# Start-up of the projection phase: constants built inside the projection block, split weight loads, later value-weight preparation, and moved chunk loads and statistics

A Trainium2 kernel in raw Bass, reviewed for correctness before it was run.

## The reference

~~~python
import numpy as np
import jax
import jax.numpy as jnp
def _softmax(x, axis=-1):
    return jax.nn.softmax(x, axis=axis)
def _gelu(x):
    return jax.nn.gelu(x, approximate=True)
def _silu(x):
    return jax.nn.silu(x)
def _sigmoid(x):
    return jax.nn.sigmoid(x)
def _layernorm(x, axis=-1, eps=1e-05):
    m = jnp.mean(x, axis=axis, keepdims=True)
    v = jnp.var(x, axis=axis, keepdims=True)
    return (x - m) / jnp.sqrt(v + eps)
def _scatter_add(tgt, idx, src, axis=0):
    return tgt.at[idx].add(src)
def _segment_sum(src, seg, n):
    return jax.ops.segment_sum(src, seg, n)
kernel_name = 'mk_seq_preln_d1_jaxref_r4_7a21b0'
def setup_inputs(seed: int=0):
    np.random.seed(seed)
    _w = jnp.asarray
    def _L0_attn_setup():
        import jax, jax.numpy as jnp
        import numpy as np
        N_EMBD = 256
        N_HEAD = 16
        HEAD = N_EMBD // N_HEAD
        key = jax.random.key(seed)
        ks = jax.random.split(key, 6)
        B, S = (4, 512)
        scale = 1.0 / np.sqrt(N_EMBD)
        return {'x': jax.random.normal(ks[0], (B, S, N_EMBD), dtype=jnp.float32), 'Wq': jax.random.normal(ks[1], (N_EMBD, N_EMBD), dtype=jnp.float32) * scale, 'Wk': jax.random.normal(ks[2], (N_EMBD, N_EMBD), dtype=jnp.float32) * scale, 'Wv': jax.random.normal(ks[3], (N_EMBD, N_EMBD), dtype=jnp.float32) * scale, 'Wo': jax.random.normal(ks[4], (N_EMBD, N_EMBD), dtype=jnp.float32) * scale, 'bo': jnp.zeros((N_EMBD,), dtype=jnp.float32)}
    _L0_attn_in = _L0_attn_setup()
    def _L0_ffn_setup():
        import jax, jax.numpy as jnp
        import numpy as np
        INT8_MAX = 127.0
        def _absmax_scale(x, axes):
            amax = jnp.max(jnp.abs(x), axis=axes, keepdims=True)
            return jnp.maximum(amax, 1e-12) / INT8_MAX
        key = jax.random.key(seed)
        k1, k2 = jax.random.split(key)
        lhs = jax.random.normal(k1, (4, 2048, 256), dtype=jnp.float32)
        rhs = jax.random.normal(k2, (256, 256), dtype=jnp.float32)
        return {'lhs': lhs, 'rhs': rhs}
    _L0_ffn_in = _L0_ffn_setup()
    _d = {'L0_attn_x': _L0_attn_in['x'], 'L0_attn_Wq': _L0_attn_in['Wq'], 'L0_attn_Wk': _L0_attn_in['Wk'], 'L0_attn_Wv': _L0_attn_in['Wv'], 'L0_attn_Wo': _L0_attn_in['Wo'], 'L0_attn_bo': _L0_attn_in['bo'], 'L0_ffn_rhs': _L0_ffn_in['rhs']}
    _x0 = _d['L0_attn_x']
    _d['L0_attn_x'] = jax.random.normal(jax.random.fold_in(jax.random.key(seed), 1), (4, 2048, 256), dtype=_x0.dtype)
    del _x0
    return _d
def reference(L0_attn_x, L0_attn_Wq, L0_attn_Wk, L0_attn_Wv, L0_attn_Wo, L0_attn_bo, L0_ffn_rhs):
    def _L0_attn_ref(x, Wq, Wk, Wv, Wo, bo):
        import jax, jax.numpy as jnp
        import numpy as np
        N_EMBD = 256
        N_HEAD = 16
        HEAD = N_EMBD // N_HEAD
        B, S, _ = x.shape
        def split_heads(t):
            return t.reshape(B, S, N_HEAD, HEAD).transpose(0, 2, 1, 3)
        q = split_heads(x @ Wq)
        k = split_heads(x @ Wk)
        v = split_heads(x @ Wv)
        scores = jnp.einsum('bhqd,bhkd->bhqk', q, k) * HEAD ** (-0.5)
        causal = jnp.tril(jnp.ones((S, S), dtype=bool))
        scores = jnp.where(causal, scores, -jnp.inf)
        weights = jax.nn.softmax(scores, axis=-1)
        out = jnp.einsum('bhqk,bhkd->bhqd', weights, v)
        out = out.transpose(0, 2, 1, 3).reshape(B, S, N_EMBD)
        return out @ Wo + bo
    def _L0_ffn_ref(lhs, rhs):
        import jax, jax.numpy as jnp
        import numpy as np
        INT8_MAX = 127.0
        def _absmax_scale(x, axes):
            amax = jnp.max(jnp.abs(x), axis=axes, keepdims=True)
            return jnp.maximum(amax, 1e-12) / INT8_MAX
        lhs_scale = _absmax_scale(lhs, (2,))
        rhs_scale = _absmax_scale(rhs, (0,))
        q_lhs = jnp.clip(jnp.round(lhs / lhs_scale), -INT8_MAX, INT8_MAX).astype(jnp.int8)
        q_rhs = jnp.clip(jnp.round(rhs / rhs_scale), -INT8_MAX, INT8_MAX).astype(jnp.int8)
        acc = jax.lax.dot_general(q_lhs, q_rhs, (((2,), (0,)), ((), ())), preferred_element_type=jnp.int32)
        return acc.astype(jnp.float32) * lhs_scale * rhs_scale
    x = L0_attn_x
    x = x + _L0_attn_ref(_layernorm(x, axis=-1), L0_attn_Wq, L0_attn_Wk, L0_attn_Wv, L0_attn_Wo, L0_attn_bo)
    x = x + _L0_ffn_ref(_layernorm(x, axis=-1), L0_ffn_rhs)
    return x
_drawn_inputs = setup_inputs
def setup_inputs(seed=0):
    import zlib
    import numpy as np
    out = dict(_drawn_inputs(seed))
    spreads = {'L0_attn_bo': (0.0, 0.1)}
    factors = {}
    for name, (base, spread) in spreads.items():
        noise = np.random.default_rng([zlib.crc32(name.encode()), seed]).standard_normal(out[name].shape)
        drawn = base * np.exp(spread * noise) if base else spread * noise
        out[name] = jnp.asarray(drawn.astype(out[name].dtype))
    for name, factor in factors.items():
        out[name] = (out[name] * factor).astype(out[name].dtype)
    return out
~~~

## The kernel before

This version passed the check below.

Parts that the change does not touch are left out, as marked.

~~~python
import concourse.bass as bass
from concourse import mybir
from contextlib import ExitStack
F32 = mybir.dt.float32
F16 = mybir.dt.float16
BF16 = mybir.dt.bfloat16
I32 = mybir.dt.int32
ALU = mybir.AluOpType
ACT = mybir.ActivationFunctionType
AX = mybir.AxisListType
B, S, D = 4, 2048, 256
H, DH = 16, 16
P = 128
CH = 512
NCH = S // CH
NC = B * NCH
TPC = CH // P
KC = D // P
G = 4
NG = H // G
ITS = B * NG
NT = S // P
VW = 288
VS = DH + 1
HROWS = 3 * DH
MPARTS = 2
SROWS = HROWS + MPARTS
HALF = 64
PARTS = 3
NEG = -3.0e38
EPS = 1e-5
MAGIC = 12582912.0
SCALE = float(DH) ** -0.5
WBOUND = 16.0
ONE = 32768.0
EXPONENT = 0x7F800000
TERMS = ((0, 0), (1, 0), (0, 1))
# ... lines 38 to 44 left out
STEPS = steps_of_iteration()
NSTEP = len(STEPS)
WIDE = [sum(n for _, _, n in parts) for _, parts in STEPS]
ON_DIAGONAL = [0, 1, 3, 2]
LAG = 3
PRING = 4
# ... lines 51 to 64 left out
KINDS = kinds_of_iteration()
DIAG = [([(0, 3, 0)], [384]), ([(1, 3, 0)], [384]), ([(0, 1, 0), (1, 1, 256)], [128, 384]),
# ... lines 67 to 76 left out
TURNS, TAIL = order_of_turns()
BEGUN = TAIL[0] + 1 + 12
RING = 3
ENDS = [k for k in range(NSTEP) if k + 1 == NSTEP or STEPS[k + 1][0] != STEPS[k][0]]
VALUES = [value_blocks(k) for k in range(NSTEP)]
BEFORE = (
# ... lines 83 to 92 left out
AHEAD = 9
# ... lines 94 to 99 left out
BLOCKS = [(k, block) for k in range(NSTEP) for block in range(len(VALUES[k]))]
BEHIND_SCORES = sum(len(VALUES[k]) for k in range(NSTEP - LAG, NSTEP))
# ... lines 102 to 109 left out
def build(nc, x, Wq, Wk, Wv, Wo, bo, Wf, out):
    x_t = x.rearrange("b s d -> (b s) d")
    out_t = out.rearrange("b s d -> (b s) d")
    def dram(name, shape, dt):
        return nc.dram_tensor(name, shape, dt, kind="Internal").ap()
# ... lines 115 to 118 left out
    with ExitStack() as ctx:
        PS = ctx.enter_context(nc.psum_tensor("psum", [P, 8, 512], F32))
        identf = ctx.enter_context(nc.sbuf_tensor("identf", [P, P], F32))
        identb = ctx.enter_context(nc.sbuf_tensor("identb", [P, P], BF16))
        identh = ctx.enter_context(nc.sbuf_tensor("identh", [P, P], F16))
        maskid = ctx.enter_context(nc.sbuf_tensor("maskid", [P, 2, P], BF16))
        mask = ctx.enter_context(nc.sbuf_tensor("mask", [P, 2, P], BF16))
        eps = ctx.enter_context(nc.sbuf_tensor("eps", [P, 1], F32))
        scale = ctx.enter_context(nc.sbuf_tensor("score_scale", [P, 1], F32))
        F = last_phase_buffers(nc, ctx)
        F.vback = ctx.enter_context(nc.sbuf_tensor("f_vback", [P, KC], F32))
        constants(nc, identf, identb, identh, maskid, mask, eps)
        with ExitStack() as inner:
            A = attention_buffers(nc, inner)
            M = max_pass_buffers(nc, inner)
            project(nc, x_t, Wq, Wk, Wv, qk_d, PS, identf, identh, maskid, mask, eps, scale, A, M, F)
            attend(nc, x_t, qk_d, u_d, r_d, o_d, out_t, PS, identf, identb, identh, maskid, mask, eps, scale, Wo, bo, Wf, A, M, F)
class Attention:
    pass
def attention_buffers(nc, ctx):
    A = Attention()
    A.Q = [ctx.enter_context(nc.sbuf_tensor(f"Q{p}", [P, 2, S], F16)) for p in range(2)]
    A.K = [ctx.enter_context(nc.sbuf_tensor(f"K{p}", [P, 2, S], F16)) for p in range(2)]
    A.V = ctx.enter_context(nc.sbuf_tensor("V", [P, B * NT, VW], F32))
    A.chunk_in = [[ctx.enter_context(nc.semaphore(f"chunk_in{p}{c}")) for c in range(NCH)] for p in range(2)]
    A.stored = [ctx.enter_context(nc.semaphore(f"stored{s}")) for s in range(2)]
    A.STORES = 16 * 2 * 2 * KC
    A.LOADS = 8
    return A
def load_attention(sp, A, qk_d, it, c):
    p = it % 2
    cols = slice(c * CH, (c + 1) * CH)
# ... lines 151 to 169 left out
def max_pass_buffers(nc, ctx):
    M = MaxPass()
    M.pmax = ctx.enter_context(nc.sbuf_tensor("pmax", [P, 2, 2, NT, 4], F32))
    M.pblk = ctx.enter_context(nc.sbuf_tensor("pblk", [P, 2, 2, NCH, 4], F32))
    M.negm = ctx.enter_context(nc.sbuf_tensor("negm", [P, G * NT], F32))
    M.mparts = ctx.enter_context(nc.sbuf_tensor("mparts", [P, MPARTS, G * NT], F16))
    M.mT = ctx.enter_context(nc.sbuf_tensor("mT", [P, P], F16))
    M.mx_ready = ctx.enter_context(nc.semaphore("mx_ready"))
    M.mx_free = ctx.enter_context(nc.semaphore("mx_free"))
    M.comb = ctx.enter_context(nc.semaphore("comb"))
    M.mp_ready = ctx.enter_context(nc.semaphore("mp_ready"))
    M.mT_ready = ctx.enter_context(nc.semaphore("mT_ready"))
    M.mrows_in = ctx.enter_context(nc.semaphore("mrows_in"))
# ... lines 183 to 186 left out
    return M
def max_turn_on_pe(nc, pe, n, PS, A, M, identh, maskid, mask):
    Q, K, mx_ready, mx_free, MB = A.Q, A.K, M.mx_ready, M.mx_free, M.MB
    def max_bank(it, kind, half, bank):
# ... lines 191 to 221 left out
    if kind is None:
        pe.wait_ge(M.mp_ready, it + 1)
        nc.tensor.transpose(PS[:, at, :].bitcast(F16)[:, 0:P],
                            M.mparts[:].rearrange("p x q -> p (x q)"), identh[:]).then_inc(mx_ready, 1)
        return
    for c in chunks_of(kind) - M.arrived[it]:
# ... lines 228 to 232 left out
def combine_maxima(nc, dve, it, M):
# ... lines 234 to 240 left out
    nc.vector.tensor_reduce(negm[:], pmax[:].rearrange("p f h q j -> p (f h q) j"), axis=AX.X, op=ALU.max,
                            negate=True).then_inc(comb, 1)
    dve.wait_ge(comb, it * COMB + 2)
    nc.vector.tensor_scalar(mparts[:, 0, :], negm[:], 1.0 / ONE, None, ALU.mult).then_inc(comb, 1)
# ... lines 245 to 247 left out
def take_maxima(nc, dve, it, PS, M):
# ... lines 249 to 251 left out
    dve.wait_ge(M.mx_ready, n + 1)
    nc.vector.tensor_copy(M.mT[:], PS[:, M.MB + 2 * (n % 2), :].bitcast(F16)[:, 0:P]).then_inc(M.mx_free, 1)
    dve.wait_ge(M.mx_free, n + 1)
    dve.sem_inc(M.mT_ready, 1)
# ... lines 256 to 279 left out
def last_phase_buffers(nc, ctx):
    def sb(name, shape, dt=F32):
        return ctx.enter_context(nc.sbuf_tensor("f_" + name, shape, dt))
    F = LastPhase()
# ... lines 284 to 291 left out
    F.x_in = [ctx.enter_context(nc.semaphore(f"f_x_in{s}")) for s in range(4)]
    F.group_u, F.group_r = (F.rs[s][:].rearrange("p k n -> p (k n)") for s in range(2))
    F.group_in, F.group_ready, F.group_out = (ctx.enter_context(nc.semaphore(n)) for n in
# ... lines 295 to 299 left out
ORDER = list(range(NC - NCH)) + list(reversed(range(NC - NCH, NC)))
WHOLE = ITS - NG
READY = NC - NCH
UNITS, DELAY, UNDER = 6, 3, 14
PERIODS = NC + DELAY + 2
ADDED = 0
INSIDE, BEHIND = (0, 1, 2, 3, 4, 5), (1, 5, 0, 2, 3, 4)
# ... lines 307 to 309 left out
def load_heads(sp, F, u_d, r_d, j, o, first, heads):
    s, b, c = j % 4, ORDER[j] // NCH, ORDER[j] % NCH
    rows = slice(first * DH, (first + heads) * DH)
    src = slice(b * H + o * (P // DH) + first, b * H + o * (P // DH) + first + heads)
    sp.dma_start(F.us[s][rows, o, :], u_d[src, 0:DH, c * CH:(c + 1) * CH]).then_inc(F.x_in[s], 16)
    inverses = r_d[src, c * CH:(c + 1) * CH].unsqueeze(1).to_broadcast([heads, DH, CH])
    sp.dma_start(F.rs[s][rows, o, :], inverses).then_inc(F.x_in[s], 16)
def load_last_phase(sp, F, x_t, u_d, r_d, o_d, j):
    s, b, c = j % 4, ORDER[j] // NCH, ORDER[j] % NCH
    for o in range(KC):
        if j < READY:
            src = slice(b * H + o * (P // DH), b * H + (o + 1) * (P // DH))
            sp.dma_start(F.us[s][:, o, :], o_d[src, :, c * CH:(c + 1) * CH]).then_inc(F.x_in[s], 16)
        else:
            load_heads(sp, F, u_d, r_d, j, o, 0, P // DH - (G if o + 1 == KC else 0))
# ... lines 325 to 331 left out
def load_group(sp, F, u_d, r_d, gi):
    for half in range(2):
        rows, cols = slice(half * HALF, (half + 1) * HALF), slice(half * S // 2, (half + 1) * S // 2)
        heads = slice(gi * G, (gi + 1) * G)
        sp.dma_start(F.group_u[rows, :], u_d[heads, 0:DH, cols]).then_inc(F.group_in, 16)
        inverses = r_d[heads, cols].unsqueeze(1).to_broadcast([G, DH, S // 2])
        sp.dma_start(F.group_r[rows, :], inverses).then_inc(F.group_in, 16)
def store_group(sp, F, o_d, gi):
    sp.wait_ge(F.group_ready, gi + 1)
    for half in range(2):
        rows, cols = slice(half * HALF, (half + 1) * HALF), slice(half * S // 2, (half + 1) * S // 2)
        sp.dma_start(o_d[gi * G:(gi + 1) * G, :, cols], F.group_u[rows, :]).then_inc(F.group_out, 16)
def constants(nc, identf, identb, identh, maskid, mask, eps):
    with ExitStack() as ctx:
        set_ = ctx.enter_context(nc.semaphore("c_set"))
        done = ctx.enter_context(nc.semaphore("c_done"))
        block = ctx.enter_context(nc.Block())
        @block.gpsimd
        def _(pool):
            for m in (identf, identb, identh, maskid, mask):
                nc.gpsimd.memset(m[:], 0.0).then_inc(set_, 1)
            nc.gpsimd.memset(eps[:], EPS).then_inc(done, 1)
            pool.wait_ge(set_, 5)
            for m in (identf, identb, identh):
                nc.gpsimd.affine_select(out=m[:], in_=m[:], compare_op=ALU.not_equal, fill=1.0, base=0,
                                        pattern=[[-1, P]], channel_multiplier=1).then_inc(done, 1)
            for half in range(2):
                rows = slice(half * HALF, (half + 1) * HALF)
                pool.wait_ge(done, 4 + 4 * half)
                for i in range(2):
                    nc.gpsimd.affine_select(out=maskid[rows, i, :], in_=maskid[rows, i, :],
                                            compare_op=ALU.not_equal, fill=1.0, base=i * HALF,
                                            pattern=[[-1, P]], channel_multiplier=1).then_inc(done, 1)
                    nc.gpsimd.affine_select(out=mask[rows, i, :], in_=mask[rows, i, :], compare_op=ALU.is_ge,
                                            fill=NEG, base=i * HALF, pattern=[[-1, P]],
                                            channel_multiplier=1).then_inc(done, 1)
            pool.wait_ge(done, 12)
def project(nc, x_t, Wq, Wk, Wv, qk_d, PS, identf, identh, maskid, mask, eps, scale, A, M, F):
    ctx = ExitStack()
    with ctx:
        def sb(name, shape, dt=F32):
            return ctx.enter_context(nc.sbuf_tensor(name, shape, dt))
        def sem(name):
            return ctx.enter_context(nc.semaphore(name))
# ... lines 376 to 391 left out
        gmax = sb("gmax", [2, 1])
        gpow = sb("gpow", [2, 1])
        gdiag = sb("gdiag", [2, 2])
        ones2 = sb("ones2", [2, P])
        wpow = sb("wpow", [P, 2])
        winv = sb("winv_qk", [P, 2])
        w_in = sem("w_in")
        x_in = [sem(f"x_in{s}") for s in range(2)]
        fixed = sem("fixed")
        pmax_set = sem("pmax_set")
        wmax_ready = sem("wmax_ready")
        wmaxT = sem("wmaxT")
        pow_ready = sem("pow_ready")
        pow_spread = sem("pow_spread")
# ... lines 406 to 427 left out
        QK = 2 * KC
        PLACES, FIRST, COMBINE = 6, 2, NC - 2
        block = ctx.enter_context(nc.Block())
        def turns_at(n, place):
# ... lines 432 to 439 left out
            return range(0)
        @block.sync
        def _(sp):
            def load(n):
                sp.dma_start(xs[n % 2][:], x_t[n * CH:(n + 1) * CH, :]
                             .rearrange("(t p) d -> p t d", p=P)).then_inc(x_in[n % 2], 16)
            load(0)
            for t, src in zip(w, (Wq, Wk, Wv)):
                sp.dma_start(t[:], src.rearrange("(k p) n -> p k n", p=P)).then_inc(w_in, 16)
            load(1)
            for n in range(NC):
                b, c, s = n // NCH, n % NCH, n % 2
                if n + 2 < NC:
                    sp.wait_ge(xn_ready, 2 * n + 2)
                    load(n + 2)
                for i in range(2):
                    sp.wait_ge(lo_ready, n * QK + KC * (i + 1))
                    for p in range(2):
                        for o in range(KC):
                            heads = slice(b * H + o * (P // DH), b * H + (o + 1) * (P // DH))
                            sp.dma_start(qk_d[i][heads, p, :, c * CH:(c + 1) * CH],
                                         part[s][p][:, i * KC + o, :]).then_inc(stored[s], 16)
                    if n == COMBINE and i == 0:
                        max_rows(sp, A.Q, M, 0)
                if n < NCH:
                    if n == 0:
                        sp.wait_ge(fixed, 2)
                    sp.wait_ge(stored[s], (n // 2 + 1) * STORES)
                    load_attention(sp, A, qk_d, 0, n)
                elif n < 2 * NCH:
                    if n == NCH:
# ... lines 471 to 473 left out
        def _(pool):
            def constant_rows(k):
                for half in range(2):
                    rows = slice(half * HALF + 32, (half + 1) * HALF)
                    nc.gpsimd.memset(k[rows, :, :], ONE).then_inc(fixed, 1)
            def normalise(n):
                s = n % 2
                pool.wait_ge(rstd_ready, n + 1)
                pool.wait_ge(xn_ready, 2 * n)
                pool.wait_ge(xl_ready, 2 * n - 2)
                for t in range(TPC):
                    i = nc.gpsimd.tensor_scalar(xn[s][:, t, :], xs[s][:, t, :], nmean[s][:, t:t + 1],
                                                rstd[s][:, t:t + 1], ALU.add, ALU.mult)
                    if t % 2 == 1:
                        i.then_inc(xn_ready, 1)
            def low_rows(n):
                s = n % 2
                for half in range(2):
                    at = slice(2 * half, 2 * half + 2)
                    pool.wait_ge(xh_ready, 2 * n + half + 1)
                    if n >= 2 and half == 0:
                        pool.wait_ge(tposed, n - 1)
                    nc.gpsimd.tensor_tensor(xp[s][:, 1, at, :], xn[s][:, at, :], xp[s][:, 0, at, :],
                                            ALU.subtract).then_inc(xl_ready, 1)
            low_rows(0)
            low_rows(1)
            pool.wait_ge(xl_ready, 4)
            constant_rows(A.K[0])
            pool.wait_ge(fixed, 2)
            nc.gpsimd.memset(A.V[:, :, H * VS:VW], 0.0).then_inc(fixed, 1)
            nc.gpsimd.memset(A.V[:, :, 0:H * VS].rearrange("p k (h e) -> p k h e", e=VS)[:, :, :, DH], 1.0
                             ).then_inc(fixed, 1)
            pool.wait_ge(fixed, 4)
            normalise(2)
            low_rows(2)
            pool.wait_ge(xl_ready, 6)
            constant_rows(A.K[1])
            pool.wait_ge(fixed, 6)
            for n in range(3, NC):
                normalise(n)
                low_rows(n)
        @block.vector
        def _(dve):
            def statistics(n):
                s = n % 2
                dve.wait_ge(x_in[s], (n // 2 + 1) * 16)
                if n >= 2:
                    dve.wait_ge(xn_ready, 2 * n - 2)
                for t in range(TPC):
                    i = nc.vector.bn_stats(stats[s][:, t, :], xs[s][:, t, :])
# ... lines 524 to 534 left out
            def normalise(n):
                s = n % 2
                dve.wait_ge(rstd_ready, n + 1)
                for t in range(TPC):
                    i = nc.vector.tensor_scalar(xn[s][:, t, :], xs[s][:, t, :], nmean[s][:, t:t + 1],
                                                rstd[s][:, t:t + 1], ALU.add, ALU.mult)
                    if t % 2 == 1:
                        i.then_inc(xn_ready, 1)
            def low_part(n, j):
                s = n % 2
# ... lines 545 to 552 left out
                if n == COMBINE and place == 0:
                    combine_maxima(nc, dve, 0, M)
                if n == COMBINE and place == 2:
                    take_maxima(nc, dve, 0, PS, M)
            def scale_weights():
                nc.vector.memset(ones2[:], 1.0).then_inc(w_step, 1)
                dve.wait_ge(w_in, 48)
                for i in range(2):
                    m = nc.vector.tensor_reduce(wmax[:, i:i + 1], w[i][:].rearrange("p k n -> p (k n)"), axis=AX.X,
                                                op=ALU.max, apply_absolute_value=True)
                m.then_inc(wmax_ready, 1)
                dve.wait_ge(wmaxT, 1)
                nc.vector.tensor_reduce(gmax[:], PS[0:2, 7, 0:P], axis=AX.X, op=ALU.max).then_inc(w_step, 1)
                dve.wait_ge(w_step, 2)
                nc.vector.tensor_scalar(gmax[:], gmax[:], 1e-12, None, ALU.max).then_inc(w_step, 1)
                dve.wait_ge(w_step, 3)
                nc.vector.tensor_scalar(gpow[:].bitcast(I32), gmax[:].bitcast(I32), EXPONENT, None,
                                        ALU.bitwise_and).then_inc(w_step, 1)
                dve.wait_ge(w_step, 4)
                nc.vector.tensor_scalar(gdiag[:], identf[0:2, 0:2], gpow[:, 0:1], None,
                                        ALU.mult).then_inc(pow_ready, 1)
                dve.wait_ge(pow_spread, 1)
                nc.vector.tensor_scalar(wpow[:], PS[:, 7, 256:258], 1.0 / WBOUND, None, ALU.mult).then_inc(w_step, 1)
                dve.wait_ge(w_step, 5)
                nc.vector.reciprocal(winv[:], wpow[:]).then_inc(w_step, 1)
                nc.vector.scalar_tensor_tensor(out=scale[:], in0=wpow[:, 0:1], scalar=SCALE,
                                               in1=wpow[:, 1:2], op0=ALU.mult, op1=ALU.mult).then_inc(w_step, 1)
                dve.wait_ge(w_step, 6)
# ... lines 581 to 587 left out
                dve.wait_ge(w_step, 7)
            def scale_value_weight():
                dve.wait_ge(vT_raw, 1)
                of = PS[:, 6, :].rearrange("p (o r) -> p o r", o=KC)
                nc.vector.tensor_reduce(cmax[:], of, axis=AX.X, op=ALU.max,
                                        apply_absolute_value=True).then_inc(v_step, 1)
                dve.wait_ge(v_step, 1)
                nc.vector.tensor_scalar(cmax[:], cmax[:], 1e-12, None, ALU.max).then_inc(v_step, 1)
# ... lines 596 to 612 left out
            variance(0)
            nc.vector.memset(M.pmax[:], NEG).then_inc(pmax_set, 1)
            one_over_std(0)
            normalise(0)
            scale_weights()
            statistics(1)
            variance(1)
            dve.wait_ge(pmax_set, 1)
            one_over_std(1)
            normalise(1)
            scale_value_weight()
            for n in range(NC):
                low_part(n, 0)
                turns(n, 0)
                low_part(n, 1)
                turns(n, 1)
                low_part(n, 2)
                turns(n, 2)
                low_part(n, 3)
                turns(n, 3)
                if n + 2 < NC:
                    statistics(n + 2)
                    variance(n + 2)
                turns(n, 4)
                if n + 2 < NC:
                    one_over_std(n + 2)
                turns(n, 5)
        @block.scalar
        def _(act):
            def root(n):
                s = n % 2
                act.wait_ge(var_ready, n + 1)
                nc.scalar.activation(std[s][:], mv[s][:, :, 1], ACT.Sqrt, bias=eps[:, 0:1]).then_inc(std_ready, 1)
            def high_rows(n, half):
                s, at = n % 2, slice(2 * half, 2 * half + 2)
                act.wait_ge(xn_ready, 2 * n + half + 1)
                if n >= 2 and half == 0:
                    act.wait_ge(tposed, n - 1)
                nc.scalar.copy(xp[s][:, 0, at, :], xn[s][:, at, :]).then_inc(xh_ready, 1)
            def take_xT(n):
                act.wait_ge(tposed, n + 1)
                if n >= 2:
                    act.wait_ge(v_ready, (n - 1) * KC)
                for i in range(2):
                    nc.scalar.copy(xT[n % 2][:, i].rearrange("p k t -> p (k t)"),
                                   PS[:, i, :].bitcast(F16)).then_inc(xT_ready, 1)
            root(0)
            for half in range(2):
                high_rows(0, half)
            root(1)
            take_xT(0)
            for half in range(2):
                high_rows(1, half)
            act.wait_ge(vT_back, 1)
            nc.scalar.copy(wp[2][:].rearrange("p i k c -> p (i k c)"),
                           PS[:, 7, :].bitcast(F16)).then_inc(wv_ready, 1)
            for n in range(NC):
                s = n % 2
                for j in range(QK):
                    act.wait_ge(qk_ready, n * QK + j + 1)
                    if n >= 2 and j == 0:
                        act.wait_ge(stored[s], n // 2 * STORES)
                    nc.scalar.copy(part[s][0][:, j], PS[:, j, :]).then_inc(hi_ready, 1)
                    if j < 2 <= n + 1 < NC:
                        high_rows(n + 1, j)
                if n + 1 < NC:
                    take_xT(n + 1)
                else:
                    nc.scalar.preload_act_table_set("natural_log_exp_and_others")
                for j in range(KC):
                    if j == 1 and n + 2 < NC:
                        root(n + 2)
                    act.wait_ge(v_ready, n * KC + j + 1)
                    nc.scalar.copy(A.V[:, n * TPC + 2 * j:n * TPC + 2 * j + 2, 0:H * VS]
                                   .rearrange("p t (h e) -> p t h e", e=VS)[:, :, :, 0:DH],
# ... lines 688 to 690 left out
        def _(pe):
# ... lines 692 to 696 left out
            def transpose(n):
                s = n % 2
                pe.wait_ge(xl_ready, 2 * n + 2)
                if n >= 1:
                    pe.wait_ge(lo_ready, (n - 1) * QK + 2)
# ... lines 702 to 707 left out
                m.then_inc(tposed, 1)
            def value_weight(back):
                if not back:
                    for o in range(KC):
# ... lines 712 to 717 left out
                for i in range(2):
                    for k in range(KC):
                        for o in range(KC):
                            at = ((i * KC + k) * KC + o) * P
                            m = nc.tensor.transpose(PS[:, 7, :].bitcast(F16)[:, at:at + P],
                                                    vT[:, i, o, k * P:(k + 1) * P], identh[:])
                m.then_inc(vT_back, 1)
            pe.wait_ge(wmax_ready, 1)
            nc.tensor.transpose(PS[0:2, 7, 0:P], wmax[:], identf[:]).then_inc(wmaxT, 1)
            value_weight(False)
            transpose(0)
            pe.wait_ge(pow_ready, 1)
            nc.tensor.matmul(PS[:, 7, 256:258], ones2[:], gdiag[:], start=True, stop=True).then_inc(pow_spread, 1)
            for n in range(NC):
                s = n % 2
                pe.wait_ge(xT_ready, 2 * n + 1)
                for j in range(QK):
                    i, o = j // KC, j % KC
                    if n == 0 and o == 0:
                        pe.wait_ge(w_scaled, 2 * i + 2)
                    if n >= 1 and i == 1:
                        pe.wait_ge(v_taken, (n - 1) * KC + o + 1)
                    for of_w, of_x in TERMS:
                        if j == 0 and of_x == 1:
                            pe.wait_ge(xT_ready, 2 * n + 2)
                        for k in range(KC):
                            m = nc.tensor.matmul(PS[:, j, :], wp[i][:, of_w, k, o * P:(o + 1) * P],
                                                 xT[s][:, of_x, k, :], start=(of_w, of_x, k) == (0, 0, 0),
                                                 stop=(of_x, k) == (1, KC - 1))
                    m.then_inc(qk_ready, 1)
                    if n == 0 and j == 1:
                        value_weight(True)
                    turns(n, j)
                if n + 1 < NC:
                    transpose(n + 1)
                turns(n, 4)
                if n == 0:
                    pe.wait_ge(wv_ready, 1)
                for j in range(KC):
                    pe.wait_ge(lo_ready, n * QK + KC + j + 1)
                    for t in (2 * j, 2 * j + 1):
                        for of_w, of_x in TERMS:
# ... lines 760 to 767 left out
def attend(nc, x_t, qk_d, u_d, r_d, o_d, out_t, PS, identf, identb, identh, maskid, mask, eps, scale, Wo, bo, Wf, A, M, F):
    ctx = ExitStack()
    SN, sums, inv = F.SN, F.sums, F.inv
    with ctx:
        def sb(name, shape, dt=F32):
            return ctx.enter_context(nc.sbuf_tensor(name, shape, dt))
        def sem(name):
            return ctx.enter_context(nc.semaphore(name))
# ... lines 776 to 833 left out
        PIECES = [((NCH - 1 - i) * CH, CH) for i in range(NCH)]
        YB, TB, ZB = M.MB, M.MB + 2, M.MB + 2
# ... lines 836 to 853 left out
        SB, UB, MB = 0, RING, M.MB
        NS = G * NSTEP
        block = ctx.enter_context(nc.Block())
        @block.sync
        def _(sp):
# ... lines 859 to 863 left out
            def inverses_from(it):
                sp.wait_ge(inv_ready, it + 1)
                sp.dma_start(r_d[it * G:(it + 1) * G, :].rearrange("h (a n) -> (h a) n", n=SN),
                             inv[:]).then_inc(r_stored, 16)
            sp.dma_start(wf[:], Wf.rearrange("(k p) n -> p k n", p=P)).then_inc(w_in, 16)
            sp.dma_start(bo_in[:], bo.rearrange("(o n) -> o n", o=1)).then_inc(w_in, 16)
            sp.dma_start(F.wo[:], Wo.rearrange("(k p) n -> p k n", p=P)).then_inc(w_in, 16)
            for s in range(2):
                sp.wait_ge(A.stored[s], NC // 2 * A.STORES)
# ... lines 873 to 908 left out
            def last_inverses(i):
                cols, n, at = piece_of(i)
                sp.wait_ge(linv_ready, i + 1)
                sp.dma_start(r_d[(ITS - 1) * G:, cols].rearrange("h (a n) -> h a n", n=n),
                             linv[:, at]).then_inc(lr_stored, 16)
            def load(j):
                sp.wait_ge(x1_ready, j - 3)
                sp.wait_ge(F.group_out, min(WHOLE, (ORDER[j] // NCH + 1) * NG) * 32)
# ... lines 917 to 949 left out
        def _(pe):
            def scores(it, k, pair):
                c, parts = STEPS[k]
                for half in range(2):
# ... lines 954 to 962 left out
                    m.then_inc(s_ready, 1)
            def values(it, k, block):
                c, parts = STEPS[k]
                kb, at, to, n = VALUES[k][block]
# ... lines 967 to 980 left out
            def ffn_weight(stage):
                if stage == 0:
                    pe.wait_ge(w_in, 48)
                    for o in range(KC):
                        for k in range(KC):
# ... lines 986 to 1075 left out
        @block.scalar
        def _(act):
            by = nc.scalar.alloc_register("score_scale")
            nc.scalar.reg_load(by, scale[0:1, 0:1].bitcast(I32))
            def take(it, ci):
                n = it * NCH + ci
                act.wait_ge(p_free, it * NSTEP + ENDS[ci] + 1)
                if n >= 2:
                    act.wait_ge(u_stored[ci % 2], n // 2 * 16)
                nc.scalar.copy(ust[ci % 2][:], PS[:, UB, :]).then_inc(u_staged, 1)
            def over_scale(j, half):
                if half == 0:
                    act.wait_ge(over_ready, j + 1)
                for t in (2 * half, 2 * half + 1):
                    i = nc.scalar.activation(hn[j % 3][:, t, :], hn[j % 3][:, t, :], ACT.Copy,
# ... lines 1091 to 1093 left out
            def take_hT(j):
                act.wait_ge(hT_ps, j + 1)
                if j >= 2:
                    act.wait_ge(z_ready, j - 1)
                nc.scalar.copy(hT[j % 2][:].rearrange("p k t -> p (k t)"),
                               PS[:, TB, :].bitcast(BF16)).then_inc(hT_ready, 1)
            def log_of_variance(j):
                act.wait_ge(var_ready, j + 1)
                nc.scalar.activation(logvar[j % 2], mv[j % 2][:, :, 1], ACT.Ln, bias=eps[:, 0:1]).then_inc(log_ready, 1)
            def one_over_std(j):
                act.wait_ge(log_ready, j + 1)
                nc.scalar.activation(rstd[j % 4][:], logvar[j % 2], ACT.Exp, scale=-0.5).then_inc(rstd_ready, 1)
            def unit(p, u):
                if u in (0, 1) and 0 <= p - 2 < NC:
# ... lines 1108 to 1114 left out
            for it in range(ITS):
                for k, n in enumerate(WIDE):
                    g = it * NSTEP + k
                    if g == 0:
                        act.wait_ge(A.stored[0], NC // 2 * A.STORES)
                    if g == PRING - 2:
                        act.wait_ge(A.stored[1], NC // 2 * A.STORES)
                    for h in range(G):
                        if h == 2 and k - LAG in ENDS:
# ... lines 1124 to 1126 left out
                        i = it * NS + G * k + h
                        act.wait_ge(s_ready, i + 1)
                        if h == 0 and g >= PRING:
                            act.wait_ge(p_free, g - PRING + 1)
                        nc.scalar.activation(prob[g % PRING][:, h, 0:n], PS[:, SB + i % RING, 0:n],
                                             ACT.Exp, scale=by).then_inc(exp_done, 1)
                        if h % 2 == 1 and it + 1 == ITS:
                            for p, u in units_at(2 * k + h // 2):
# ... lines 1135 to 1139 left out
        @block.gpsimd
        def _(pool):
            def bias_parts():
                nc.gpsimd.memset(F.ones3[:], 1.0).then_inc(bo_parts, 1)
                pool.wait_ge(w_in, 48)
                for o in range(KC):
                    nc.gpsimd.tensor_scalar(wo[:, o, :], wo[:, o, :], F.vback[:, o:o + 1], 1.0, ALU.mult,
                                            ALU.mult).then_inc(wo_scaled, 1)
                for h in range(2):
                    nc.gpsimd.tensor_copy(bo_row[:, 0, h, :], bo_in[:]).then_inc(bo_parts, 1)
                pool.wait_ge(bo_parts, 3)
                nc.gpsimd.tensor_tensor(bo_rest[:], bo_in[:], bo_row[:, 0, 0, :], ALU.subtract).then_inc(bo_parts, 1)
                pool.wait_ge(bo_parts, 4)
                for h in range(2):
                    nc.gpsimd.tensor_copy(bo_row[:, 1, h, :], bo_rest[:]).then_inc(bo_parts, 1)
                pool.wait_ge(bo_parts, 6)
                for h in range(2):
                    nc.gpsimd.tensor_tensor(bo_row[:, 2, h, :], bo_rest[:], bo_row[:, 1, h, :],
                                            ALU.subtract).then_inc(bo_parts, 1)
            def divide(j):
                pool.wait_ge(x_in[j % 4], loaded(j))
                nc.gpsimd.tensor_tensor(us[j % 4][:], us[j % 4][:], rs[j % 4][:], ALU.mult).then_inc(oT_ready, 1)
            def normalise_group(gi):
                pool.wait_ge(F.group_in, (gi + 1) * 64)
                nc.gpsimd.tensor_tensor(F.group_u, F.group_u, F.group_r, ALU.mult).then_inc(F.group_ready, 1)
            def residual(j):
                pool.wait_ge(z_taken, 2 * j + 2)
                nc.gpsimd.tensor_tensor(tmp[j % 2][:], tmp[j % 2][:], x1[j % 4][:], ALU.add).then_inc(yo_ready, 1)
            def unit(p, third):
                if third == (0 if p < READY else 2) and READY <= p + 1 < UNDER:
# ... lines 1170 to 1175 left out
            for it in range(ITS):
                if it == 1:
                    bias_parts()
                for k, (c, parts) in enumerate(STEPS):
# ... lines 1180 to 1184 left out
                    if parts[0][0] < TPC * c:
                        continue
                    pool.wait_ge(exp_done, it * NS + G * k + G)
                    for _, at, _ in parts:
                        d = prob[(it * NSTEP + k) % PRING][:, :, at:at + P]
                        nc.gpsimd.affine_select(out=d, in_=d, compare_op=ALU.is_ge, fill=0.0, base=0,
                                                pattern=[[0, G], [1, P]], channel_multiplier=-1).then_inc(masked, 1)
            for p in range(UNDER, PERIODS):
                for third in range(3):
                    unit(p, third)
        @block.vector
        def _(dve):
# ... lines 1197 to 1201 left out
            def ffn_weight():
# ... lines 1203 to 1205 left out
                nc.vector.tensor_reduce(wamax[:], wf[:], axis=AX.X, op=ALU.max,
                                        apply_absolute_value=True).then_inc(wt, 1)
                dve.wait_ge(wt, 2)
                nc.vector.tensor_scalar(wscale[:], wamax[:], 1e-12, 1.0 / 127.0, ALU.max, ALU.mult).then_inc(wt, 1)
# ... lines 1210 to 1225 left out
            def add_x(j):
# ... lines 1227 to 1232 left out
                nc.vector.tensor_tensor(x1[j % 4][:].rearrange("p t d -> p (t d)"),
                                        PS[:, YB:YB + 2, :].rearrange("p b n -> p (b n)"),
                                        xs[j % 4][:].rearrange("p t d -> p (t d)"), ALU.add).then_inc(x1_ready, 1)
            def statistics(j):
                dve.wait_ge(x1_ready, j + 1)
                for t in range(TPC):
# ... lines 1239 to 1251 left out
            def row_maxima(j):
                dve.wait_ge(hn_ready, j + 1)
                nc.vector.tensor_reduce(amax[j % 4][:], hn[j % 3][:], axis=AX.X, op=ALU.max,
                                        apply_absolute_value=True).then_inc(amax_ready, 1)
            def row_scales(j):
                dve.wait_ge(amax_ready, j + 1)
# ... lines 1258 to 1323 left out
_INS = ['L0_attn_x', 'L0_attn_Wq', 'L0_attn_Wk', 'L0_attn_Wv', 'L0_attn_Wo', 'L0_attn_bo', 'L0_ffn_rhs']
def kernel(**inputs):
# ... lines 1326 to 1331 left out
    for name in _INS:
        a = _np.ascontiguousarray(inputs[name])
        arrays[f"in_{name}"] = a
        args.append(nc.dram_tensor(f"in_{name}", a.shape, _mybir.dt.from_np(a.dtype), kind="ExternalInput").ap())
    out = nc.dram_tensor("out_0", (B, S, D), F32, kind="ExternalOutput").ap()
# ... lines 1337 to 1340 left out
~~~

## The change

The change shortens the start of the kernel. The constants lose their own block and barrier and are built on GpSimd at the head of the projection, with each user waiting on `c_done`. The V weight gets its own load semaphore `wv_in`, so query and key scaling starts once two weights have landed. Value-weight preparation moves behind the first query/key products, the x loads of later chunks move ahead of `load_attention`, and their layer-norm statistics are issued earlier in each trip.

~~~diff
--- before.py
+++ after.py
@@ -126,13 +126,12 @@
         eps = ctx.enter_context(nc.sbuf_tensor("eps", [P, 1], F32))
         scale = ctx.enter_context(nc.sbuf_tensor("score_scale", [P, 1], F32))
         F = last_phase_buffers(nc, ctx)
         F.vback = ctx.enter_context(nc.sbuf_tensor("f_vback", [P, KC], F32))
-        constants(nc, identf, identb, identh, maskid, mask, eps)
         with ExitStack() as inner:
             A = attention_buffers(nc, inner)
             M = max_pass_buffers(nc, inner)
-            project(nc, x_t, Wq, Wk, Wv, qk_d, PS, identf, identh, maskid, mask, eps, scale, A, M, F)
+            project(nc, x_t, Wq, Wk, Wv, qk_d, PS, identf, identb, identh, maskid, mask, eps, scale, A, M, F)
             attend(nc, x_t, qk_d, u_d, r_d, o_d, out_t, PS, identf, identb, identh, maskid, mask, eps, scale, Wo, bo, Wf, A, M, F)
 class Attention:
     pass
 def attention_buffers(nc, ctx):
@@ -340,34 +339,29 @@
     sp.wait_ge(F.group_ready, gi + 1)
     for half in range(2):
         rows, cols = slice(half * HALF, (half + 1) * HALF), slice(half * S // 2, (half + 1) * S // 2)
         sp.dma_start(o_d[gi * G:(gi + 1) * G, :, cols], F.group_u[rows, :]).then_inc(F.group_out, 16)
-def constants(nc, identf, identb, identh, maskid, mask, eps):
-    with ExitStack() as ctx:
-        set_ = ctx.enter_context(nc.semaphore("c_set"))
-        done = ctx.enter_context(nc.semaphore("c_done"))
-        block = ctx.enter_context(nc.Block())
-        @block.gpsimd
-        def _(pool):
-            for m in (identf, identb, identh, maskid, mask):
-                nc.gpsimd.memset(m[:], 0.0).then_inc(set_, 1)
-            nc.gpsimd.memset(eps[:], EPS).then_inc(done, 1)
-            pool.wait_ge(set_, 5)
-            for m in (identf, identb, identh):
-                nc.gpsimd.affine_select(out=m[:], in_=m[:], compare_op=ALU.not_equal, fill=1.0, base=0,
-                                        pattern=[[-1, P]], channel_multiplier=1).then_inc(done, 1)
-            for half in range(2):
-                rows = slice(half * HALF, (half + 1) * HALF)
-                pool.wait_ge(done, 4 + 4 * half)
-                for i in range(2):
-                    nc.gpsimd.affine_select(out=maskid[rows, i, :], in_=maskid[rows, i, :],
-                                            compare_op=ALU.not_equal, fill=1.0, base=i * HALF,
-                                            pattern=[[-1, P]], channel_multiplier=1).then_inc(done, 1)
-                    nc.gpsimd.affine_select(out=mask[rows, i, :], in_=mask[rows, i, :], compare_op=ALU.is_ge,
-                                            fill=NEG, base=i * HALF, pattern=[[-1, P]],
-                                            channel_multiplier=1).then_inc(done, 1)
-            pool.wait_ge(done, 12)
-def project(nc, x_t, Wq, Wk, Wv, qk_d, PS, identf, identh, maskid, mask, eps, scale, A, M, F):
+def constants(nc, pool, identf, identb, identh, maskid, mask, eps, c_set, c_done):
+    nc.gpsimd.memset(eps[:], EPS).then_inc(c_done, 1)
+    for m in (identf, identh, identb, maskid, mask):
+        nc.gpsimd.memset(m[:], 0.0).then_inc(c_set, 1)
+    for k, m in enumerate((identf, identh, identb)):
+        pool.wait_ge(c_set, k + 1)
+        nc.gpsimd.affine_select(out=m[:], in_=m[:], compare_op=ALU.not_equal, fill=1.0, base=0,
+                                pattern=[[-1, P]], channel_multiplier=1).then_inc(c_done, 1)
+    pool.wait_ge(c_set, 5)
+    for half in range(2):
+        rows = slice(half * HALF, (half + 1) * HALF)
+        pool.wait_ge(c_done, 4 + 4 * half)
+        for i in range(2):
+            nc.gpsimd.affine_select(out=maskid[rows, i, :], in_=maskid[rows, i, :],
+                                    compare_op=ALU.not_equal, fill=1.0, base=i * HALF,
+                                    pattern=[[-1, P]], channel_multiplier=1).then_inc(c_done, 1)
+            nc.gpsimd.affine_select(out=mask[rows, i, :], in_=mask[rows, i, :], compare_op=ALU.is_ge,
+                                    fill=NEG, base=i * HALF, pattern=[[-1, P]],
+                                    channel_multiplier=1).then_inc(c_done, 1)
+    pool.wait_ge(c_done, 12)
+def project(nc, x_t, Wq, Wk, Wv, qk_d, PS, identf, identb, identh, maskid, mask, eps, scale, A, M, F):
     ctx = ExitStack()
     with ctx:
         def sb(name, shape, dt=F32):
             return ctx.enter_context(nc.sbuf_tensor(name, shape, dt))
@@ -394,9 +388,11 @@
         gdiag = sb("gdiag", [2, 2])
         ones2 = sb("ones2", [2, P])
         wpow = sb("wpow", [P, 2])
         winv = sb("winv_qk", [P, 2])
+        c_set, c_done = sem("c_set"), sem("c_done")
         w_in = sem("w_in")
+        wv_in = sem("wv_in")
         x_in = [sem(f"x_in{s}") for s in range(2)]
         fixed = sem("fixed")
         pmax_set = sem("pmax_set")
         wmax_ready = sem("wmax_ready")
@@ -443,16 +439,16 @@
             def load(n):
                 sp.dma_start(xs[n % 2][:], x_t[n * CH:(n + 1) * CH, :]
                              .rearrange("(t p) d -> p t d", p=P)).then_inc(x_in[n % 2], 16)
             load(0)
-            for t, src in zip(w, (Wq, Wk, Wv)):
-                sp.dma_start(t[:], src.rearrange("(k p) n -> p k n", p=P)).then_inc(w_in, 16)
+            for t, src, there in zip(w, (Wq, Wk, Wv), (w_in, w_in, wv_in)):
+                sp.dma_start(t[:], src.rearrange("(k p) n -> p k n", p=P)).then_inc(there, 16)
             load(1)
             for n in range(NC):
                 b, c, s = n // NCH, n % NCH, n % 2
-                if n + 2 < NC:
-                    sp.wait_ge(xn_ready, 2 * n + 2)
-                    load(n + 2)
+                if n == 0:
+                    sp.wait_ge(xn_ready, 2)
+                    load(2)
                 for i in range(2):
                     sp.wait_ge(lo_ready, n * QK + KC * (i + 1))
                     for p in range(2):
                         for o in range(KC):
@@ -460,8 +456,11 @@
                             sp.dma_start(qk_d[i][heads, p, :, c * CH:(c + 1) * CH],
                                          part[s][p][:, i * KC + o, :]).then_inc(stored[s], 16)
                     if n == COMBINE and i == 0:
                         max_rows(sp, A.Q, M, 0)
+                if n + 3 < NC:
+                    sp.wait_ge(xn_ready, 2 * n + 4)
+                    load(n + 3)
                 if n < NCH:
                     if n == 0:
                         sp.wait_ge(fixed, 2)
                     sp.wait_ge(stored[s], (n // 2 + 1) * STORES)
@@ -494,13 +493,14 @@
                     if n >= 2 and half == 0:
                         pool.wait_ge(tposed, n - 1)
                     nc.gpsimd.tensor_tensor(xp[s][:, 1, at, :], xn[s][:, at, :], xp[s][:, 0, at, :],
                                             ALU.subtract).then_inc(xl_ready, 1)
+            constants(nc, pool, identf, identb, identh, maskid, mask, eps, c_set, c_done)
             low_rows(0)
-            low_rows(1)
-            pool.wait_ge(xl_ready, 4)
+            pool.wait_ge(xl_ready, 2)
             constant_rows(A.K[0])
             pool.wait_ge(fixed, 2)
+            low_rows(1)
             nc.gpsimd.memset(A.V[:, :, H * VS:VW], 0.0).then_inc(fixed, 1)
             nc.gpsimd.memset(A.V[:, :, 0:H * VS].rearrange("p k (h e) -> p k h e", e=VS)[:, :, :, DH], 1.0
                              ).then_inc(fixed, 1)
             pool.wait_ge(fixed, 4)
@@ -555,9 +555,9 @@
                 if n == COMBINE and place == 2:
                     take_maxima(nc, dve, 0, PS, M)
             def scale_weights():
                 nc.vector.memset(ones2[:], 1.0).then_inc(w_step, 1)
-                dve.wait_ge(w_in, 48)
+                dve.wait_ge(w_in, 32)
                 for i in range(2):
                     m = nc.vector.tensor_reduce(wmax[:, i:i + 1], w[i][:].rearrange("p k n -> p (k n)"), axis=AX.X,
                                                 op=ALU.max, apply_absolute_value=True)
                 m.then_inc(wmax_ready, 1)
@@ -568,8 +568,9 @@
                 dve.wait_ge(w_step, 3)
                 nc.vector.tensor_scalar(gpow[:].bitcast(I32), gmax[:].bitcast(I32), EXPONENT, None,
                                         ALU.bitwise_and).then_inc(w_step, 1)
                 dve.wait_ge(w_step, 4)
+                dve.wait_ge(c_done, 2)
                 nc.vector.tensor_scalar(gdiag[:], identf[0:2, 0:2], gpow[:, 0:1], None,
                                         ALU.mult).then_inc(pow_ready, 1)
                 dve.wait_ge(pow_spread, 1)
                 nc.vector.tensor_scalar(wpow[:], PS[:, 7, 256:258], 1.0 / WBOUND, None, ALU.mult).then_inc(w_step, 1)
@@ -619,20 +620,22 @@
             variance(1)
             dve.wait_ge(pmax_set, 1)
             one_over_std(1)
             normalise(1)
-            scale_value_weight()
             for n in range(NC):
                 low_part(n, 0)
                 turns(n, 0)
                 low_part(n, 1)
                 turns(n, 1)
                 low_part(n, 2)
                 turns(n, 2)
                 low_part(n, 3)
+                if n == 0:
+                    scale_value_weight()
+                if n + 2 < NC:
+                    statistics(n + 2)
                 turns(n, 3)
                 if n + 2 < NC:
-                    statistics(n + 2)
                     variance(n + 2)
                 turns(n, 4)
                 if n + 2 < NC:
                     one_over_std(n + 2)
@@ -655,18 +658,16 @@
                     act.wait_ge(v_ready, (n - 1) * KC)
                 for i in range(2):
                     nc.scalar.copy(xT[n % 2][:, i].rearrange("p k t -> p (k t)"),
                                    PS[:, i, :].bitcast(F16)).then_inc(xT_ready, 1)
+            act.wait_ge(c_done, 1)
             root(0)
             for half in range(2):
                 high_rows(0, half)
+            take_xT(0)
             root(1)
-            take_xT(0)
             for half in range(2):
                 high_rows(1, half)
-            act.wait_ge(vT_back, 1)
-            nc.scalar.copy(wp[2][:].rearrange("p i k c -> p (i k c)"),
-                           PS[:, 7, :].bitcast(F16)).then_inc(wv_ready, 1)
             for n in range(NC):
                 s = n % 2
                 for j in range(QK):
                     act.wait_ge(qk_ready, n * QK + j + 1)
@@ -676,8 +677,12 @@
                     if j < 2 <= n + 1 < NC:
                         high_rows(n + 1, j)
                 if n + 1 < NC:
                     take_xT(n + 1)
+                    if n == 0:
+                        act.wait_ge(vT_back, 1)
+                        nc.scalar.copy(wp[2][:].rearrange("p i k c -> p (i k c)"),
+                                       PS[:, 7, :].bitcast(F16)).then_inc(wv_ready, 1)
                 else:
                     nc.scalar.preload_act_table_set("natural_log_exp_and_others")
                 for j in range(KC):
                     if j == 1 and n + 2 < NC:
@@ -721,14 +726,16 @@
                             at = ((i * KC + k) * KC + o) * P
                             m = nc.tensor.transpose(PS[:, 7, :].bitcast(F16)[:, at:at + P],
                                                     vT[:, i, o, k * P:(k + 1) * P], identh[:])
                 m.then_inc(vT_back, 1)
+            pe.wait_ge(c_done, 12)
             pe.wait_ge(wmax_ready, 1)
             nc.tensor.transpose(PS[0:2, 7, 0:P], wmax[:], identf[:]).then_inc(wmaxT, 1)
-            value_weight(False)
-            transpose(0)
             pe.wait_ge(pow_ready, 1)
             nc.tensor.matmul(PS[:, 7, 256:258], ones2[:], gdiag[:], start=True, stop=True).then_inc(pow_spread, 1)
+            transpose(0)
+            pe.wait_ge(wv_in, 16)
+            value_weight(False)
             for n in range(NC):
                 s = n % 2
                 pe.wait_ge(xT_ready, 2 * n + 1)
                 for j in range(QK):
@@ -744,13 +751,13 @@
                             m = nc.tensor.matmul(PS[:, j, :], wp[i][:, of_w, k, o * P:(o + 1) * P],
                                                  xT[s][:, of_x, k, :], start=(of_w, of_x, k) == (0, 0, 0),
                                                  stop=(of_x, k) == (1, KC - 1))
                     m.then_inc(qk_ready, 1)
-                    if n == 0 and j == 1:
-                        value_weight(True)
                     turns(n, j)
                 if n + 1 < NC:
                     transpose(n + 1)
+                if n == 0:
+                    value_weight(True)
                 turns(n, 4)
                 if n == 0:
                     pe.wait_ge(wv_ready, 1)
                 for j in range(KC):
~~~

## The check

The check is the build for the chip, then a run in the instruction-level simulator with its race detector on. The run must end, and the outputs must be finite and agree with the reference within bounds. The ways it can end:

A. it passes
B. a data race: two accesses to the same memory (SBUF, PSUM or DRAM) that nothing orders, a PSUM bank conflict among them
C. a semaphore race: a wait that different increments can meet, or an increment or clear that is not ordered with a wait and can change what the wait sees
D. deadlock or hang: instructions wait on each other for ever, whether the build finds the cycle, the simulator stops, or the run times out
E. NaN or inf turns up in an output or on the way
F. wrong values: finite, but they differ from the reference by more than the check allows
G. a read of memory that was never written or still holds another tile's data, or an access out of bounds
H. the build refuses the kernel: no space, an operand or instruction that the hardware rules do not allow, or a check of the builder such as low-precision accumulation
I. the chip stops the program with an error

## The review, before the run

**Constants without the barrier.** `c_done` receives 1 (eps) + 3 (identities) + 8 (half masks) = 12.
- PE is the only visible reader of `identh`, `maskid` and `mask` in this phase, and it opens with `pe.wait_ge(c_done, 12)`.
- ACT reads `eps` in `root` after `c_done` 1, and the eps memset is the first Pool instruction.
- DVE reads `identf` for `gdiag` after `c_done` 2. It has also already passed `wmaxT`, which PE gives only after 12.
- `identb` is used in `attend`, behind the block end.

**Partial waits.** The identities wait for `c_set` 1, 2 and 3 while five memsets are outstanding. One engine makes these increments in program order, and the memset order matches the enumerate order. The passing version already relies on this for Pool: `normalise` increments `xn_ready` twice with no wait between, and ACT waits for the first. The masks wait for `c_set` 5 and `c_done` 4 and 8, which are full groups.

**Weights.** `w_in` now gets 2×16 and DVE waits for 32, then reads `w[0]` and `w[1]`. PE reads `w[2]` after `wv_in` 16. Both are full counts.

**PSUM bank 7.** Its sequence is wmax transpose, `gmax` read, pow matmul after `pow_ready`, `wpow` read, back transposes, then ACT copy after `vT_back`.
- The back transposes must follow DVE's value scaling, which comes after the `wpow` read.
- That wait is in a left-out part of `value_weight`. The old version needed it too, because PE could reach j == 1 without any other ordering on that scaling.
- PE waits for `wv_ready` before the V products, so the ACT read ends before the max turns use banks 4 to 7.

**PSUM bank 6.** It is written before the loop and read after `vT_raw`. No qk, transpose or V product touches it at n = 0; those use banks 0 to 3.

**Start-up cycle hunt.**
- PE does wmax transpose, pow matmul, `transpose(0)` (needs `xl_ready` 2), `value_weight(False)`, then qk.
- DVE's `scale_weights` needs from PE only `wmaxT` and `pow_spread`, both ahead of `transpose(0)`.
- ACT's `take_xT(0)` needs `tposed` 1, and `root(1)` then needs `var_ready` 2, which needs no further ACT work.
- Pool's `low_rows(1)` now follows `constant_rows(A.K[0])`, which waits only on Pool itself.

**Trip n = 0.** DVE runs `low_part` 0 to 3 and then `scale_value_weight`; `vT_raw` is already given. PE does `transpose(1)` (`lo_ready` 2, `xl_ready` 4) and then `value_weight(True)`. ACT does `take_xT(1)` and then waits for `vT_back`. The orders agree. The V products need `lo_ready` 3 and 4, given before value scaling.

**Chunk loads.** `load(n + 3)` overwrites `xs[(n + 1) % 2]` after `xn_ready` 2n+4, so `normalise(n + 1)` is complete, and its statistics precede it through rstd.
- Loads 0, 1 and 2 come first, then 3 to 15 from n = 0 to 12. None is missed or repeated.
- `x_in[s]` has one load in flight per slot.

**Earlier statistics.** At trip n, `statistics(n + 2)` needs `load(n + 2)`. SP issues it in trip n−1 after `lo_ready` 4n and `xn_ready` 2n+2, before that trip's `stored` wait.
- `normalise(n + 1)` depends on rstd from trip n−1 and on earlier low rows, not on PE's turns at n. The extra wait ahead of `load_attention` therefore closes no cycle through `chunk_in`.
- At COMBINE = 14 there are no more loads, and `mT_ready` comes from DVE place 2, ahead of `low_part(14, 3)`.

**Pool memsets.** The K0 rows still complete (`fixed` 2) before the V memsets add 3 and 4. K1 still ends at 6. `normalise(2)` still waits for `xl_ready` 2, so dropping the wait for 4 exposes nothing.

**Numerics.** No arithmetic changes.

**Least trusted place.** The partial `c_set`/`c_done` waits, together with the left-out wait in `value_weight`. Precedent in the passing version covers the first, and necessity in that version covers the second.

A 87%, B 4%, C 3%, D 4%, E 0.5%, F 0.5%, G 0.5%, H 0.4%, I 0.1%

Forecast: A

## The result

The version passed the check. It also gave the right result on a Trainium2 chip.

## An earlier try

An earlier version of this change failed with a semaphore race:

~~~text
SemaphoreRace: DVE (I-578) waits for semaphore $125 w_in >= 32, which can be met by SP (I-53) (incremented it to 16), SP (I-54) (incremented it to 32) and also by SP (I-54) (incremented it to 32), SP (I-55) (incremented it to 48): on hardware the wait may pass after either.
~~~

From that version to this one:

~~~diff
--- before.py
+++ after.py
@@ -385,18 +385,19 @@
         wmax = sb("wmax_qk", [P, 2])
         gmax = sb("gmax", [2, 1])
         gpow = sb("gpow", [2, 1])
         gdiag = sb("gdiag", [2, 2])
         ones2 = sb("ones2", [2, P])
         wpow = sb("wpow", [P, 2])
         winv = sb("winv_qk", [P, 2])
         c_set, c_done = sem("c_set"), sem("c_done")
         w_in = sem("w_in")
+        wv_in = sem("wv_in")
         x_in = [sem(f"x_in{s}") for s in range(2)]
         fixed = sem("fixed")
         pmax_set = sem("pmax_set")
         wmax_ready = sem("wmax_ready")
         wmaxT = sem("wmaxT")
         pow_ready = sem("pow_ready")
         pow_spread = sem("pow_spread")
         w_step = sem("w_step")
         w_scaled = sem("w_scaled")
@@ -433,20 +434,20 @@
             if at >= before + 3:
                 return share(TAIL[0] + 1, BEGUN, at - before - 3, (NC - COMBINE) * PLACES - 3)
             return range(0)
         @block.sync
         def _(sp):
             def load(n):
                 sp.dma_start(xs[n % 2][:], x_t[n * CH:(n + 1) * CH, :]
                              .rearrange("(t p) d -> p t d", p=P)).then_inc(x_in[n % 2], 16)
             load(0)
-            for t, src in zip(w, (Wq, Wk, Wv)):
-                sp.dma_start(t[:], src.rearrange("(k p) n -> p k n", p=P)).then_inc(w_in, 16)
+            for t, src, there in zip(w, (Wq, Wk, Wv), (w_in, w_in, wv_in)):
+                sp.dma_start(t[:], src.rearrange("(k p) n -> p k n", p=P)).then_inc(there, 16)
             load(1)
             for n in range(NC):
                 b, c, s = n // NCH, n % NCH, n % 2
                 if n == 0:
                     sp.wait_ge(xn_ready, 2)
                     load(2)
                 for i in range(2):
                     sp.wait_ge(lo_ready, n * QK + KC * (i + 1))
                     for p in range(2):
@@ -726,19 +727,19 @@
                             m = nc.tensor.transpose(PS[:, 7, :].bitcast(F16)[:, at:at + P],
                                                     vT[:, i, o, k * P:(k + 1) * P], identh[:])
                 m.then_inc(vT_back, 1)
             pe.wait_ge(c_done, 12)
             pe.wait_ge(wmax_ready, 1)
             nc.tensor.transpose(PS[0:2, 7, 0:P], wmax[:], identf[:]).then_inc(wmaxT, 1)
             pe.wait_ge(pow_ready, 1)
             nc.tensor.matmul(PS[:, 7, 256:258], ones2[:], gdiag[:], start=True, stop=True).then_inc(pow_spread, 1)
             transpose(0)
-            pe.wait_ge(w_in, 48)
+            pe.wait_ge(wv_in, 16)
             value_weight(False)
             for n in range(NC):
                 s = n % 2
                 pe.wait_ge(xT_ready, 2 * n + 1)
                 for j in range(QK):
                     i, o = j // KC, j % KC
                     if n == 0 and o == 0:
                         pe.wait_ge(w_scaled, 2 * i + 2)
                     if n >= 1 and i == 1:
~~~

## Which parts matter

Each of these was run through the same check:

- the change without its part at lines 464 to 559 (from `if n < NCH:`) of the kernel before: deadlocked ("DeadlockException: Deadlock detected! / simulate(): machine quiescent with 25 timeline(s) still parked — deadlock: /   core 0 I-1079: parked on SemWait { wait: SyncWait { sync_type: semaphore, id: 124, ant_name: Some("c_done"), wait_mode: sem_ge_imm, wait_value: Some(1), wait_reg: None }, receive_overhead_ns: 4 }")

## Why

**Weight loads: an earlier try decides this place.** That try kept `then_inc(w_in, 16)` on all three weight DMAs while DVE waited for `w_in >= 32`.
- The tool refused it: the wait "can be met by SP (I-53) (incremented it to 16), SP (I-54) (incremented it to 32) and also by SP (I-54) (incremented it to 32), SP (I-55) (incremented it to 48)".
- A count of 32 out of 48 does not say which two loads have landed. The Trainium skill's page "DMA: Bandwidth & Descriptors" explains why: DMAs finish independently, and one in flight can fill the count meant for another.
- Now `w_in` receives exactly 32 and `wv_in` exactly 16. `dve.wait_ge(w_in, 32)` and `pe.wait_ge(wv_in, 16)` each ask for everything their semaphore will get.

**Constants: a run with a part left out supports this place.** With the part at lines 464 to 559 dropped, the simulator deadlocked and printed a wait on `c_done` for value 1.
- The only wait of that value is `act.wait_ge(c_done, 1)`. The dropped part holds the only call of `constants`, so nothing raised `c_done`.
- The same part holds the `load(n + 3)` block and the change of the `w_in` wait from 48 to 32. Dropping either should also hang: loads 3 to 15 would be missing, or DVE would wait for 48 with 32 available. Neither was run alone, and only one of the 25 parked timelines is printed.
- In the full version `c_done` reaches 1 + 3 + 8 = 12. The eps memset comes first, `identf` second, so the waits for 1 and 2 name the right producers. PE waits for all 12.

**Partial waits on compute increments.** `pool.wait_ge(c_set, k + 1)` is met while later memsets are outstanding. All five increments come from Pool, in the order `(identf, identh, identb, maskid, mask)`, whose first three names are in the order of the enumerate. The detector accepted this. Swapping two of the three identity names in one tuple only would let an `affine_select` start before its own memset is known to be done (not run).

**x chunks.** `load(n + 3)` writes `xs[(n + 1) % 2]`, which held chunk n + 1. Each chunk gives `xn_ready` two increments, so 2n + 4 means that chunk is normalised. A wait of 2n + 2 would by itself cover chunks up to n only. The `lo_ready` waits ahead of it may already order the rest, through DVE's own order at n = 0 and ACT's `high_rows(n + 1, j)` later (not run; the body of `low_part` is left out). Each parity of `x_in` has one load in flight, because a chunk's normalisation follows the statistics that waited for its load.

**Value weight.** In trip n = 0 three engines moved together.
- PE runs qk, `transpose(1)`, then `value_weight(True)`.
- DVE runs four `low_part` calls, then `scale_value_weight()`.
- ACT runs its four high copies and `take_xT(1)`, then `act.wait_ge(vT_back, 1)`.

Suppose ACT's wait had stayed before its loop. ACT would hold back the high copies behind `vT_back`. PE gives `vT_back` after `transpose(1)`, which waits for `lo_ready` 2. If DVE's low parts consume those high copies, as the names suggest, the ring closes (not run; the body of `low_part` is left out).

**Not settled.** Waits inside the left-out lines of `value_weight`, `low_part` and `max_turn_on_pe` are vouched for by the passing runs, not by reading. The moves were not tried one at a time, and no timing is shown.

## On a chip

This version also gave the right result on a Trainium2 chip, as the result states, so the usual doubt after a simulator pass is largely answered. One correct run does not cover every timing; that the Pool chain is sound across the eight cores rests on the code's semaphore waits between dependent instructions, which is what the skill's "GPSIMD Engine Reference" asks for where one core reads partitions that another core wrote.

## The review in hindsight

The forecast of A was right. The deciding steps were counting `w_in` as 2×16 against 32 and `wv_in` as 16, with "Both are full counts", and following PE, DVE and ACT through trip n = 0 in code order. The first is exactly where the earlier try had failed.

One real weakness: the review did not say why a full count matters there. It put the least trust in the partial `c_set`/`c_done` waits, together with a left-out wait in `value_weight`. It did say that one engine makes those increments in program order, and added precedent from the passing version. What it left out is the other half: the weight loads are separate DMAs whose completions have no order among themselves. With both halves stated, the `c_set` waits deserve more trust and the splitting of `w_in` becomes the line that carries the change.

## What to carry to other kernels

When a wait on a semaphore shared by several DMAs in flight together, whose completions have no order among themselves, is lowered so that work can start earlier, give the transfers not waited for their own semaphore: a partial count does not say which of these transfers landed, and the detector rejected it here. Partial counts of increments made by one compute engine in program order were accepted here. When set-up code moves from its own block into a running one, check that its call, every consumer's wait and the semaphore totals move together, since a missing call can leave an engine parked for ever and a missing wait can be a race.
